# A change to a kernel

A Trainium2 kernel in raw Bass for eight cores. Each change is traced through the code before it is run; then its result is given, and at the end why.

## The inputs

From the reference program:

~~~python
kernel_name = 'mk_xattn_ffn_d2_seqx_r8_77def8'
~~~

The reference program's inputs, by name, type and shape, before any split over the cores:

~~~text
x: float32 [4, 512, 128]
ctx_1024: float32 [4, 32, 128]
mask_BxS2_bk0: bool [4, 32]
L0_xattn_qkv_w: float32 [384, 128]
L0_xattn_qkv_b: float32 [384]
L0_xattn_sa_out_w: float32 [128, 128]
L0_xattn_sa_out_b: float32 [128]
L0_xattn_in_proj_w: float32 [384, 128]
L0_xattn_in_proj_b: float32 [384]
L0_xattn_mha_out_w: float32 [128, 128]
L0_xattn_mha_out_b: float32 [128]
L0_xattn_lin1_w: float32 [512, 128]
L0_xattn_lin1_b: float32 [512]
L0_xattn_lin2_w: float32 [128, 512]
L0_xattn_lin2_b: float32 [128]
L0_xattn_ln1_g: float32 [128]
L0_xattn_ln1_b: float32 [128]
L0_xattn_ln2_g: float32 [128]
L0_xattn_ln2_b: float32 [128]
L0_xattn_ln3_g: float32 [128]
L0_xattn_ln3_b: float32 [128]
L0_ffn_gate_w: float32 [128, 8]
L0_ffn_gate_b: float32 [8]
L0_ffn_w1: float32 [8, 128, 128]
L0_ffn_b1: float32 [8, 128]
L0_ffn_w2: float32 [8, 128, 128]
L0_ffn_b2: float32 [8, 128]
L1_xattn_ln_x_w: float32 [128]
L1_xattn_ln_x_b: float32 [128]
L1_xattn_ln_l_w: float32 [128]
L1_xattn_ln_l_b: float32 [128]
L1_xattn_Wq: float32 [128, 512]
L1_xattn_Wkv: float32 [128, 1024]
L1_xattn_q_scale: float32 [64]
L1_xattn_k_scale: float32 [64]
L1_xattn_Wo: float32 [512, 128]
L1_xattn_ln_o_w: float32 [128]
L1_xattn_ln_o_b: float32 [128]
L1_ffn_gate_weight: float32 [32, 128]
L1_ffn_e_score_correction_bias: float32 [32]
L1_ffn_experts_gate_up: float32 [32, 128, 128]
L1_ffn_experts_down: float32 [32, 128, 64]
L1_ffn_shared_gate_w: float32 [128, 128]
L1_ffn_shared_up_w: float32 [128, 128]
L1_ffn_shared_down_w: float32 [128, 128]
~~~

## The kernel

This version passes the check below. Parts that the changes do not touch are left out, as marked.

~~~python
from contextlib import ExitStack
import concourse.bass as bass
from concourse import mybir
F32, F16, U8 = mybir.dt.float32, mybir.dt.float16, mybir.dt.uint8
ALU = mybir.AluOpType
ACT = mybir.ActivationFunctionType
AX = mybir.AxisListType
P = 128
CORES, B, S, M = 8, 4, 512, 32
HALVES = CORES // B
SH = S // HALVES
NT = SH // P
KT = S // P
H0, D0 = 8, 16
FF = 512
FC = FF // P
# ... lines 17 to 20 left out
HG = P // M
# ... lines 22 to 29 left out
EPS = 1e-5
# ... lines 31 to 35 left out
WS = 2.0 ** 10
AS = 2.0 ** 6
DS = 1.0 / (WS * AS)
QS = 2.0 ** 8
KS = 2.0 ** 5
PARTS = 2
# ... lines 42 to 60 stand in the diff
ITEMS = [("ctx", 0, 0)] + [("own", h, kp) for kp in range(KT // 2) for h in range(H1)]
FIRST_ITEMS = 1 + H1
LAG = 2
OF_GROUP = [[n for n, i in enumerate(ITEMS) if i[0] == "own" and i[1] // HG == g] for g in range(GROUPS)]
GROUP_START, GROUP_END = [z[0] for z in OF_GROUP], [z[-1] for z in OF_GROUP]
DV = D1 + 1
SLOTS = 3
SIM_BANK = [n % 2 if n < FIRST_ITEMS else n % 3 for n in range(len(ITEMS))]
def last_user(slots, n):
# ... lines 70 to 99 stand in the diff
    late.down/2 late.gate_up/11 late.weigh/4 late.down/3 late.gate_up/12 late.weigh/5 late.down/4 late.gate_up/13
    late.weigh/6 late.down/5 late.gate_up/14 late.weigh/7 late.down/6 late.gate_up/15 late.weigh/8 late.down/7
    late.gate_up/16 late.weigh/9 late.down/8 late.weigh/10 late.down/9 late.weigh/11 late.down/10 late.weigh/12
    late.down/11 late.weigh/13 late.down/12 late.weigh/14 late.weigh/15 late.turned late.down/13 late.ffn_back
"""
def steps(text):
    out = []
    for word in text.split():
        stream, step = word.split(".")
        name, *k = step.split("/")
        k = tuple(int(z) for z in k)
        of = {"own": OWN, "other": OTHER, "late": LATE, "set": SETUP}[stream]
# ... lines 112 to 118 stand in the diff
def offsets(cols):
    at, out = 0, {}
    for name, n in cols:
        out[name] = (at, n)
        at += n
    return out
def named(step):
    return step if isinstance(step, tuple) else (step, 0)
def two_layer_kernel(nc, x, ctx_in, ctxT_in, mask, slabs_in, rows, b2_in, sel0_in, sel1_in, out):
    with ExitStack() as stack:
        def sb(name, shape, dt=F32):
            return stack.enter_context(nc.sbuf_tensor("s_" + name, shape, dt))
        def sem(name):
            return stack.enter_context(nc.semaphore(name))
        def per_half(name):
            return [sem(f"{name}_{s}") for s in ("own", "other")]
        def per_stream(name):
            return [sem(f"{name}_{s}") for s in ("own", "other", "late")]
# ... lines 137 to 140 left out
        nrm = sb("nrm", [P, 3, SH])
        feat = sb("feat", [P, 3, SH])
        stat = sb("stat", [P, 3, NT, 6])
        mv = sb("mv", [P, 3, NT, 2])
        ve, rstd = sb("ve", [P, 3, NT]), sb("rstd", [P, 3, NT])
# ... lines 146 to 183 left out
        slab = [gbuf[:, PIECE:] if s is SLAB_G else sb("slab%d" % k, [P, width(s)])[:, :] for k, s in enumerate(SLABS)]
        RW = sb("RW", [P, width(ROWS)])
        where = {name: slab[k][:, at:at + n] for k, s in enumerate(SLABS) for name, (at, n) in offsets(s).items()}
        row = {name: RW[:, at:at + n] for name, (at, n) in offsets(ROWS).items()}
        def W(name, k=None, n=P):
            return where[name] if k is None else where[name][:, k * n:(k + 1) * n]
        def piece16(piece, part):
            _, _, _, cols = PIECES[piece]
            at = 2 * PIECE * piece + part * cols
            return gbuf[:, :].bitcast(F16)[:, at:at + cols]
# ... lines 194 to 198 left out
        ident = W("ident")
        id16 = sb("id16", [P, P], F16)
        b2 = sb("b2", [PARTS * E0, P])
        b2p, b2_low = sb("b2p", [P, P], F16), sb("b2_low", [PARTS * E0, P], F16)
        sel0 = sb("sel0", [P, E0 * P], F16)
# ... lines 204 to 221 stand in the diff
        kc16 = arow[:, 0, :].bitcast(F16).rearrange("p (h d) -> p h d", h=H1)
        kc = sb("kc", [P, H1, P], F16)
        q16 = sb("q16", [P, NT, H1, 2 * D1], F16)
        fu_homes = [slab[IN_E][:, :], hT[:, :, :, :].rearrange("p h j s -> p (h j s)"),
# ... lines 226 to 232 left out
        shift, mb = sb("shift", [P, 1]), sb("mb", [P, 1])
        PS = stack.enter_context(nc.psum_tensor("PS", [P, 8, 512], F32))
        TR, RS, SA, SB_ = 0, 1, 2, 3
        def bank(hf, which):
            return PS[:, 4 * hf + which, :]
        TURNED_K = [(RS, TR), (SA, SB_)]
        PROBS = [SB_, SA]
        HIDDEN = [SA, SB_, TR, RS]
        EXPERT, EXPERT_OUT = [SA, TR], [RS, SB_]
        SIM = [bank(0, SA), bank(0, SB_), bank(1, SA)]
        PV = [[bank(g, RS), bank(g, TR)] for g in range(GROUPS)]
        OUT_TURN, LAST_TURN = bank(1, SB_), [bank(1, SB_), bank(1, SA)]
        WO_PS = [bank(0, RS), bank(0, TR)]
        GATE_PS, UP_PS = [bank(0, SA), bank(0, SB_)], [bank(0, RS), bank(1, TR)]
# ... lines 247 to 251 left out
        def out_turn(g, t, q):
            return LAST_TURN[t][:, q * P:(q + 1) * P] if g == GROUPS - 1 else both(OUT_TURN, q)[:, t * P:(t + 1) * P]
        x_loaded = per_half("x_loaded")
# ... lines 255 to 262 stand in the diff
            "qkv0_psum", "qk0_ready", "vp_ready", "id_ready", "b2_ready", "shift_ready"))
        ctx1_psum, kc_copied, ssc_ready, rnc_ready, kc16_ready, kc_ready, vc_ready, vc_ones, vt_ones = (
            sem(n) for n in ("ctx1_psum", "kc_copied", "ssc_ready", "rnc_ready", "kc16_ready", "kc_ready",
                             "vc_ready", "vc_ones", "vt_ones"))
# ... lines 267 to 273 stand in the diff
        split_ready = sem("split_ready")
        xb_ready, prod_psum = per_half("xb_ready"), per_stream("prod_psum")
        attn0_psum, attn0_dve, attn0_act = (per_half(n) for n in (
# ... lines 277 to 279 left out
        EXPED, PT0_READY, PT1_READY = 1, 2, 3
        GATE, WEIGHTS = 1, 2
        lin1_psum, hid_act, hid_dve = per_half("lin1_psum"), per_half("hid_act"), per_half("hid_dve")
        gate_psum = per_stream("gate_psum")
        comb_ready, combT_ready = sem("comb_ready"), sem("combT_ready")
        h_psum, relu_ready, down_done, gate_read, summed = (per_half(n) for n in (
            "h_psum", "relu_ready", "down_done", "gate_read", "summed"))
        k_psum, sqk_ready, ssk_ready, rnk_ready, k_scaled, k_high, k_low, kT_psum, kA_ready, v_psum, v_ready = (
            per_half(n) for n in ("k_psum", "sqk_ready", "ssk_ready", "rnk_ready", "k_scaled", "k_high", "k_low",
                                  "kT_psum", "kA_ready", "v_psum", "v_ready"))
        q_psum, sqq_ready, ssq_ready, rnq_ready, q_used, q_high, q_low, qT_psum, qT_ready, qB_ready = (
            sem(n) for n in (
            "q_psum", "sqq_ready", "ssq_ready", "rnq_ready", "q_used", "q_high", "q_low", "qT_psum", "qT_ready",
                             "qB_ready"))
        sim_psum, exp_done, pv_done, group_psum, arow_ready, aT_psum, aT_ready, sig_ready = (sem(n) for n in (
            "sim_psum", "exp_done", "pv_done", "group_psum", "arow_ready", "aT_psum", "aT_ready", "sig_ready"))
        lno_ready, b2_split, idle_ready = (sem(n) for n in ("lno_ready", "b2_split", "idle_ready"))
        g_psum, u_psum, w1_psum, silu_ready, u_copied, early_gated, u_gated, act_ready, ffn_psum, y_ready = (
            sem(n) for n in ("g_psum", "u_psum", "w1_psum", "silu_ready", "u_copied", "early_gated", "u_gated",
# ... lines 299 to 305 stand in the diff
        def up_free(p):
            return (u_copied, p + 1) if p < EARLY else (u_gated, p - EARLY + 1)
        block = stack.enter_context(nc.Block())
        def tile(t):
            return slice(t * P, (t + 1) * P)
        @block.sync
        def _(sp):
# ... lines 313 to 318 stand in the diff
            for k in (IN_K, IN_F, IN_E):
                sp.dma_start(slab[k], slabs_in[k]).then_inc(slab_in[k], 16)
            sp.wait_ge(zeroed, 2)
            sp.dma_start(sel0[0:PARTS * E0, :], sel0_in).then_inc(small_in, 16)
            sp.dma_start(b2[:, :], b2_in).then_inc(small_in, 16)
            sp.dma_start(maskb[:, :], mask).then_inc(small_in, 16)
            sp.dma_start(slab[IN_G], slabs_in[IN_G]).then_inc(slab_in[IN_G], 16)
            sp.dma_start(sel1[0:PARTS * E1, :], sel1_in).then_inc(small_in, 16)
            sp.dma_start(slab[IN_D], slabs_in[IN_D]).then_inc(slab_in[IN_D], 16)
            sp.wait_ge(b2_split, 1)
            sp.dma_start(b2p[E0:PARTS * E0, :], b2_low[E0:PARTS * E0, :]).then_inc(b2_ready, 16)
            for t in range(NT):
                sp.wait_ge(y_ready, t + 1)
                sp.dma_start(out.rearrange("(p t) f -> p t f", p=P)[:, t, :], Y[:, tile(t)]).then_inc(stored, 16)
            sp.wait_ge(stored, NT * 16)
        SMALL_IN = 64
# ... lines 335 to 344 stand in the diff
                    last = nc.tensor.transpose(to[:, h, :], src[:, h, :], id16[:, :])
                return last
            def mm3(dst, stat_parts, mov_parts):
                mm(dst, stat_parts[0], mov_parts[0], start=True, stop=False)
                mm(dst, stat_parts[0], mov_parts[1], start=False, stop=False)
# ... lines 350 to 368 stand in the diff
                    mm(bank(1, SA)[:, 0:M], W("wkT"), ctxT[:, :], start=True, stop=True)
                    mm(bank(1, SA)[:, M:2 * M], W("wvT"), ctxT[:, :], start=True, stop=True).then_inc(kv0_psum, 1)
                elif name == "ctx_turn":
                    pe.wait_ge(slab_in[IN_I], 16)
                    pe.wait_ge(ctx_nrm_ready, 1)
# ... lines 374 to 435 stand in the diff
                    if h == OTHER:
                        pe.wait_ge(vc_ready, 1)
                    for g in range(2):
# ... lines 439 to 442 left out
                elif name == "ca":
                    pe.wait_ge(vp_ready, 1)
                    rows_product([feat[:, h, :]] + [both(pT[:, h, :], g) for g in range(2)],
# ... lines 446 to 465 stand in the diff
                elif name == "gate0":
                    pe.wait_ge(feat_ready[h], 4)
                    for t in range(NT):
# ... lines 469 to 471 left out
                elif name == "hidden":
                    if k == 0:
                        pe.wait_ge(slab_in[IN_E], 16)
                    if k >= 2:
                        pe.wait_ge(relu_ready[h], k - 1)
                    mm(one(bank(h, EXPERT[k % 2])), W("w1", k), feat[:, h, :], start=True, stop=True).then_inc(h_psum[h], 1)
                elif name == "out":
# ... lines 479 to 485 left out
                    dst = bank(h, EXPERT_OUT[k % 2])
# ... lines 487 to 494 left out
                elif name in ("k_rows", "v_rows", "q_rows"):
                    nm, done = {"k_rows": ("Wk", k_psum[h]), "v_rows": ("Wv", v_psum[h]), "q_rows": ("Wq", q_psum)}[name]
                    pe.wait_ge(feat_ready[h], 5)
                    for t in range(NT):
                        if name == "v_rows":
                            pe.wait_ge(k_scaled[h], t + 1)
                        dst = bank(h, (RS, TR)[t] if name == "q_rows" else (SA, SB_)[t])
# ... lines 502 to 549 left out
            def late(step):
                name, k = named(step)
                if name == "attn":
# ... lines 553 to 565 left out
                    if k < len(ITEMS):
# ... lines 567 to 570 left out
                        for j in range(2):
                            dst = both(SIM[SIM_BANK[k]], j)
# ... lines 573 to 601 left out
                elif name == "comb1_turn":
                    pe.wait_ge(comb_ready, 1)
                    dst = bank(0, TR).bitcast(F16)
# ... lines 605 to 647 left out
        def _(act):
            def copy(dst, src, scale=1.0):
                return nc.scalar.activation(dst, src, ACT.Copy, scale=scale)
            def affine(dst, src, scale, bias):
                return nc.scalar.activation(dst, src, ACT.Identity, bias=bias, scale=scale)
            def set_up(name, piece=None):
                if name == "ctx_turn":
                    act.wait_ge(slab_in[IN_A], 16)
                    act.wait_ge(ctxT_psum, 1)
                    src = bank(0, SB_)[:, 0:M].unsqueeze(1).broadcast_to([P, HG, M])
                    affine(ctx_nT[:, :, :], src, W("lnx_w"), W("lnx_b")).then_inc(ctx_feat, 1)
# ... lines 659 to 665 stand in the diff
                    copy(kcf, bank(1, SA)).then_inc(kc_copied, 1)
# ... lines 667 to 678 stand in the diff
                    act.wait_ge(nrmT_psum[h], 1)
                    copy(feat[:, h, :], bank(h, TR)[:, 0:SH]).then_inc(feat_ready[h], 1)
                elif name in ("n1_turn", "n2_turn"):
                    n = 2 if name == "n1_turn" else 3
# ... lines 683 to 689 stand in the diff
                elif name == "probs_turn":
                    act.wait_ge(attn0_psum[h], TURNED)
                    for g in range(2):
                        copy(both(pT[:, h, :], g), one(bank(h, PROBS[g]))).then_inc(attn0_act[h], 1)
                elif name == "lin1":
                    for j in range(0, FC, 2):
                        act.wait_ge(lin1_psum[h], j + 1)
                        nc.scalar.activation(hT[:, h, j, :], one(bank(h, HIDDEN[j])), ACT.Relu,
                                             bias=W("lin1_b")[:, j:j + 1]).then_inc(hid_act[h], 1)
                elif name == "y_turn":
                    act.wait_ge(nrmT_psum[h], 4)
                    copy(feat[:, h, :], bank(h, TR)[:, 0:SH]).then_inc(feat_ready[h], 1)
                elif name == "hidden":
# ... lines 703 to 705 left out
                    nc.scalar.activation(er[:, h, k % 2, :], one(bank(h, EXPERT[k % 2])), ACT.Relu,
                                         bias=W("b1")[:, k:k + 1]).then_inc(relu_ready[h], 1)
# ... lines 708 to 724 left out
                elif name == "v_rows":
                    for t in range(NT):
                        act.wait_ge(v_psum[h], t + 1)
                        src = bank(h, (SA, SB_)[t]).rearrange("p (h d) -> p h d", d=D1)
# ... lines 729 to 747 left out
            def late(step):
                name, k = named(step)
                if name == "attn":
                    if k < len(ITEMS):
# ... lines 752 to 757 left out
                        else:
# ... lines 759 to 763 left out
                            for j in range(2):
                                hf, t = divmod(2 * kp + j, NT)
                                last = nc.scalar.activation(both(pr[:, k % SLOTS, :], j), both(SIM[SIM_BANK[k]], j), ACT.Exp,
                                                            bias=shift[:, :], scale=rnk[:, hf, t, hd:hd + 1])
# ... lines 768 to 773 left out
                elif name == "z_turn":
                    act.wait_ge(nrmT_psum[LATE], 1)
                    copy(feat[:, LATE, :], bank(1, TR)[:, 0:SH]).then_inc(feat_ready[LATE], 1)
                    copy(xh[:, :], bank(1, TR)[:, 0:SH], AS).then_inc(feat_ready[LATE], 1)
# ... lines 778 to 781 left out
                elif name == "comb1_turn":
                    act.wait_ge(gate_psum[LATE], WEIGHTS)
                    copy(comb1T[0:PARTS * E1, :], bank(0, TR).bitcast(F16)[0:PARTS * E1, 0:SH]).then_inc(combT_ready, 1)
                elif name == "gate_up":
# ... lines 786 to 789 left out
                    if k < EARLY:
                        act.wait_ge(u_psum, k + 1)
                        copy(fu_copy[:, k % 2, :], one(UP_PS[k % 2]), DS).then_inc(u_copied, 1)
                elif name == "turned":
# ... lines 794 to 801 stand in the diff
                elif stream == LATE:
                    late(step)
                else:
                    half(stream, step)
        @block.gpsimd
        def _(pool):
            g = nc.gpsimd
            steps = [0]
            def then(ins):
                steps[0] += 1
                ins.then_inc(pool_step, 1)
                pool.wait_ge(pool_step, steps[0])
# ... lines 814 to 817 left out
            def set_up(name, piece=None):
                if name == "ctx_stats":
                    pool.wait_ge(ctx_stats, 1)
                    g.tensor_tensor(crstd[:, :], cve[:, :], mhalf[0:M, 0:1], ALU.pow).then_inc(ctx_rstd, 1)
                    pool.wait_ge(ctx_rstd, 1)
                elif name == "context_kv":
                    pool.wait_ge(rows_in, 16)
                    g.tensor_tensor(qks[:, :], row["q_scale"], row["k_scale"], ALU.mult).then_inc(qks_ready, 1)
                elif name == "value_out":
                    g.tensor_copy(vc[:, :, D1:DV], W("own_group").unsqueeze(2)).then_inc(vc_ones, 1)
                elif name == "ctx_unit":
# ... lines 829 to 831 left out
                    g.tensor_tensor(rnc[:, :], nnc[:, :], W("own_group"), ALU.mult).then_inc(rnc_ready, 1)
                elif name == "ctx_scaled":
# ... lines 834 to 838 left out
                    g.tensor_tensor(k3, k3, qks[:, :].unsqueeze(1).broadcast_to([P, H1, D1]), ALU.mult)\
                        .then_inc(kcf_ready, 1)
                elif name == "b2_parts":
# ... lines 842 to 851 stand in the diff
            def rsqrt_var(s, n):
                pool.wait_ge(stats_ready[s], n)
                g.tensor_tensor(rstd[:, s, :], ve[:, s, :], mhalf[:, 0:NT], ALU.pow).then_inc(rstd_ready[s], 1)
            def half(h, step):
# ... lines 856 to 859 left out
                if name == "n1_norm":
                    pool.wait_ge(rows_in, 16)
# ... lines 862 to 864 left out
                elif name == "k_norm":
                    for t in range(NT):
                        pool.wait_ge(ssk_ready[h], t + 1)
                        then(g.tensor_tensor(nnk[:, h, t, :], ssk[:, h, t, :], mhalf[:, :], ALU.pow))
                        g.tensor_scalar(rnk[:, h, t, :], nnk[:, h, t, :], 1.0 / L2_EPS, SIM_SCALE / (QS * KS),
                                        ALU.min, ALU.mult).then_inc(rnk_ready[h], 1)
# ... lines 871 to 876 left out
            def late(step):
# ... lines 878 to 885 left out
                    rsqrt_var(LATE, 2)
                elif name == "gate_up" and k < EARLY:
                    pool.wait_ge(u_copied, k + 1)
# ... lines 889 to 896 stand in the diff
            g.memset(b2p[:, :], 0.0)
            g.memset(comb1T[:, :], 0.0)
            g.memset(sel1[:, :], 0.0).then_inc(zeroed, 1)
# ... lines 900 to 911 left out
        def _(dve):
# ... lines 913 to 915 left out
            def then(ins):
                steps[0] += 1
                ins.then_inc(dve_step, 1)
                dve.wait_ge(dve_step, steps[0])
# ... lines 920 to 923 left out
            def swap_halves(dst, src):
                v.tensor_copy(dst[0:D1], src[D1:P])
                return v.tensor_copy(dst[D1:P], src[0:D1])
# ... lines 927 to 935 stand in the diff
                    v.tensor_copy(id16[:, :], ident).then_inc(id_ready, 1)
                elif name == "ctx_stats":
                    dve.wait_ge(ctx_in_sb, 32)
                    then(v.bn_stats(cstat[:, :], ctx_rows[:, :]))
                    then(v.bn_aggr(cmv[:, :], cstat[:, :]))
                    v.tensor_scalar(cve[:, :], cmv[:, 1:2], EPS, None, ALU.add).then_inc(ctx_stats, 1)
                elif name == "fold_w":
# ... lines 943 to 982 stand in the diff
                elif name == "ctx_unit":
                    dve.wait_ge(kc_copied, 1)
                    v.tensor_reduce(ssc[:, :], heads(sqc), AX.X, ALU.add).then_inc(ssc_ready, 1)
                elif name == "ctx_halves":
# ... lines 987 to 996 stand in the diff
                elif name == "shift":
                    dve.wait_ge(small_in, SMALL_IN)
                    dve.wait_ge(qks_ready, 1)
# ... lines 1000 to 1003 left out
                    v.tensor_scalar(mb[:, :], mb[:, :], shift[:, :], None, ALU.add).then_inc(shift_ready, 1)
# ... lines 1005 to 1009 left out
            def spread(s, twice=False):
                for t in range(NT):
                    last = v.bn_aggr(mv[:, s, t, :], stat[:, s, t, :])
                then(last)
                gain, add = (1.0 + EPS, EPS * EPS) if twice else (1.0, EPS)
                v.tensor_scalar(ve[:, s, :], mv[:, s, :, 1], gain, add, ALU.mult, ALU.add).then_inc(stats_ready[s], 1)
# ... lines 1016 to 1024 stand in the diff
                                                  ALU.subtract, ALU.mult)
                then(last)
            def add_normalised(s, n, to):
# ... lines 1028 to 1032 left out
            def product_stats(h, n):
                dve.wait_ge(prod_psum[h], n)
# ... lines 1035 to 1043 left out
            def half(h, step):
# ... lines 1045 to 1047 left out
                    stats(h, X0[:, h, :])
                elif name == "x_norm":
                    normalise(h, 1, X0[:, h, :])
                elif name == "fold":
# ... lines 1052 to 1058 stand in the diff
                    v.tensor_tensor(sc[:, h, :].rearrange("p (g m) -> p g m", m=M), s3,
                                    hmax[:, h, :].unsqueeze(2).broadcast_to([P, NT * H0, M]), ALU.subtract)\
                        .then_inc(attn0_dve[h], 1)
                elif name == "probs":
                    dve.wait_ge(attn0_act[h], EXPED)
# ... lines 1064 to 1072 left out
                elif name == "lin1":
                    for j in range(1, FC, 2):
                        dve.wait_ge(lin1_psum[h], j + 1)
                        v.tensor_scalar(hT[:, h, j, :], one(bank(h, HIDDEN[j])), W("lin1_b")[:, j:j + 1], 0.0,
                                        ALU.add, ALU.max).then_inc(hid_dve[h], 1)
# ... lines 1078 to 1142 left out
            def late(step):
# ... lines 1144 to 1222 left out
def kernel(**inputs):
# ... lines 1224 to 1255 left out
    for nm, m in (("gateT", gu[:, :I1]), ("upT", gu[:, I1:])):
# ... lines 1257 to 1266 left out
    shared = {
        **{"slab%d" % k: np.concatenate([part[n] for n, _ in s], axis=1) for k, s in enumerate(SLABS)},
        "rows": np.concatenate([a[across[n]] for n, _ in ROWS])[None], "b2": np.tile(a["L0_ffn_b2"], (PARTS, 1)),
# ... lines 1270 to 1272 left out
    for c in range(CORES):
        b, own = divmod(c, HALVES)
# ... lines 1275 to 1286 left out
~~~

## The check

Each version is built for the chip and then run in the instruction-level simulator with its race detector on. The run must end, and the outputs must be finite and agree with the reference within bounds. A version can fail by a data race, a semaphore race, a deadlock, NaN or inf, wrong values, a read of memory that it has not written, or a refusal by the build. The simulator fills memory that was never written with NaN and refuses most reads of bytes that still belong to an earlier tile. The race detector takes semaphore waits and drains, with what follows from them, as order. Queue order serves between TensorE's matmuls and transposes, except in the row-tile case below; on another engine it does not order a compute instruction's write after an earlier compute instruction's read, whatever the distance. It also counts as data races, when nothing orders them, two engines on one PSUM bank and 32-partition quadrant, reads included; two matmuls from different row tiles of one tiling mode into one bank and quadrant; and two Pool instructions in which different Q7 cores both read or both write the same 16 partitions, the cores being counted from each operand's start partition. A wait on an engine's compute instruction covers its earlier compute instructions. Most reads of SBUF or PSUM bytes last written under another tensor's name are refused, padding included.

## Change 1, to the kernel above

~~~diff
--- before.py
+++ after.py
@@ -42,19 +42,20 @@
 QUAD = 32
 OWN, OTHER, LATE, SETUP = 0, 1, 2, 3
 SLAB_I = [("ident", P)]
+SLAB_B = [("sa_bv", 1), ("sa_wv", P), ("sa_oT", P)]
 SLAB_A = [("head_of_row", H0), ("own_group", H1),
-          ("sa_bv", 1), ("ln1_g", 1), ("ln1_b", 1), ("bq", 1), ("bk", 1), ("bv", 1),
+          ("ln1_g", 1), ("ln1_b", 1), ("bq", 1), ("bk", 1), ("bv", 1),
           ("ln2_g", 1), ("ln2_b", 1), ("lnl_w", 1), ("lnl_b", 1), ("lin1_b", FC), ("b1", E0),
           ("lnx_w", 1), ("lnx_b", 1),
-          ("sa_wv", P), ("sa_oT", P), ("wq", P), ("wkT", P), ("wvT", P), ("mha_oT", P)]
+          ("wq", P), ("wkT", P), ("wvT", P), ("mha_oT", P)]
 SLAB_F = [("lin1T", FF), ("lin2T", FC * P), ("gate_w", E0)]
 SLAB_E = [("w1", E0 * P), ("w2", E0 * P)]
 SLAB_K = [("Wk", INNER), ("Wv", INNER), ("Wq", INNER)]
 PIECE = 512
 SLAB_G = [(nm + str(k), PIECE) for k in range(EP * P // PIECE) for nm in ("gateT", "upT")] + [("shared", 2 * P)]
 SLAB_D = [("Wo", PAIRS * P), ("route_wT", E1), ("downT", EP * P), ("sh_downT", P)]
-SLABS = [SLAB_I, SLAB_A, SLAB_K, SLAB_F, SLAB_E, SLAB_G, SLAB_D]
-IN_I, IN_A, IN_K, IN_F, IN_E, IN_G, IN_D = range(len(SLABS))
+SLABS = [SLAB_I, SLAB_B, SLAB_A, SLAB_K, SLAB_F, SLAB_E, SLAB_G, SLAB_D]
+IN_I, IN_B, IN_A, IN_K, IN_F, IN_E, IN_G, IN_D = range(len(SLABS))
 ROWS = [("sa_b", P), ("mha_b", P), ("lin2_b", P), ("ln3_g", P), ("ln3_b", P), ("lno_w", P), ("lno_b", P),
         ("gate_b", E0), ("route_b", E1), ("q_scale", D1), ("k_scale", D1)]
 PIECES = [(nm, IN_G, 0, n) for nm, n in SLAB_G]
@@ -70,30 +71,29 @@
     return max((m for m in range(n) if slots[m] == slots[n]), default=None)
 EARLY = 8
 BY_WEIGHT = 13
-SPINS = [12, 4, 3, 4, 3, 6, 5, 2, 16]
+SPINS = [8, 3, 2, 2, 2, 6, 2, 16]
 AHEAD = 4
 ROUTE_STEPS = 4
 ORDER_TEXT = """
-    set.spin/0 own.x_stats other.x_stats set.fold_w own.x_norm other.x_norm set.fold_bias set.spin/1 own.x_turn set.context_kv other.x_turn
-    set.ctx_stats own.fold other.fold own.n1_norm set.query_keys set.spin/2 set.ctx_norm set.bias_halves set.consts own.n1_turn
-    set.ctx_turn set.value_out own.scores other.n1_norm set.ctx_rows1 set.ctx_unit own.probs other.n1_turn
-    set.spin/3 other.scores set.spin/4 other.probs own.probs_turn set.ctx_scaled own.ca own.n2_norm set.ctx_halves
-    other.probs_turn other.ca own.n2_turn own.lin1 other.n2_norm own.lin2 set.ctx_turn1
-    own.n3_norm other.n2_turn set.b2_parts own.y_norm set.spin/5 other.lin1 set.spin/6 set.shift own.y_turn
-    set.spin/7
-    own.gate0 own.hidden/0 own.hidden/1 other.lin2 own.out/0 own.hidden/2 own.out/1 own.hidden/3 set.split/0 other.n3_norm
-    own.out/2 own.hidden/4 own.out/3 other.y_norm own.hidden/5 set.split/1 own.out/4 other.y_turn own.hidden/6
-    own.out/5 other.gate0 own.hidden/7 set.split/2 own.out/6 other.hidden/0 own.out/7 other.hidden/1 own.moe_back
-    other.out/0 other.hidden/2 other.out/1 other.hidden/3 set.split/3 own.lat_norm other.out/2 own.lat_turn
-    other.hidden/4 other.out/3 own.q_rows other.hidden/5 set.split/4 own.k_rows other.out/4 own.k_high/0 other.hidden/6
+    set.spin/0 own.x_stats set.fold_w set.fold_bias set.spin/1 own.x_norm set.ctx_stats other.x_stats own.x_turn own.fold
+    set.context_kv set.spin/2 own.n1_norm set.query_keys other.x_norm own.n1_turn other.x_turn set.context_v set.ctx_norm
+    own.scores own.centre set.ctx_turn own.exp other.fold set.value_out set.ctx_rows1 own.probs other.n1_norm set.value_add
+    set.spin/3 own.probs_turn other.n1_turn set.ctx_vc own.ca other.scores set.ctx_unit own.n2_norm other.centre own.n2_turn
+    set.spin/4 own.lin1 other.exp set.ctx_scaled other.probs set.ctx_halves own.lin2 other.probs_turn own.n3_norm other.ca
+    set.ctx_turn1 set.spin/5 own.y_norm other.n2_norm set.b2_parts set.shift own.y_turn set.spin/6
+    own.gate0 own.hidden/0 other.n2_turn own.hidden/1 own.out/0 own.hidden/2 other.lin1 own.out/1 own.hidden/3
+    own.out/2 other.lin2 own.hidden/4 own.out/3 other.n3_norm own.hidden/5 own.out/4 other.y_norm own.hidden/6
+    own.out/5 other.y_turn own.hidden/7 own.out/6 other.gate0 other.hidden/0 own.out/7 other.hidden/1 own.moe_back
+    other.out/0 other.hidden/2 other.out/1 other.hidden/3 own.lat_norm other.out/2 own.lat_turn
+    other.hidden/4 other.out/3 own.q_rows other.hidden/5 own.k_rows other.out/4 own.k_high/0 other.hidden/6
     own.k_low/0 own.k_high/1 own.q_unit/0 other.out/5 own.q_unit/1 own.k_low/1 other.hidden/7 own.k_turn/0
     own.k_turn/1 own.q_low/0 own.q_low/1 own.k_norm other.out/6 own.q_turn/0 own.q_turn/1 own.v_rows
-    other.out/7 other.moe_back late.attn/0 other.lat_norm late.attn/1 other.lat_turn late.attn/2 late.attn/3
+    other.out/7 other.moe_back late.attn/0 other.lat_norm late.attn/1 other.lat_turn late.attn/2 set.split/0 late.attn/3
     other.k_rows other.k_high/0 other.k_low/0 other.k_high/1 late.attn/4 late.attn/5 other.k_norm other.k_low/1
-    other.v_rows late.attn/6 set.split/5 other.k_turn/0 other.k_turn/1 late.attn/7 late.attn/8 late.attn/9
-    set.split/6 late.attn/10 late.attn/11 late.attn/12 set.split/7 late.attn/13 late.attn/14 set.split/8
-    late.attn/15 late.attn/16 late.attn/17
-    late.wo_first late.attn/18 late.wo set.spin/8 late.no_norm late.z_norm late.z_turn
+    other.v_rows late.attn/6 set.split/1 other.k_turn/0 other.k_turn/1 late.attn/7 set.split/2 late.attn/8 late.attn/9
+    set.split/3 late.attn/10 late.attn/11 set.split/4 late.attn/12 set.split/5 late.attn/13 set.split/6 late.attn/14
+    set.split/7 late.attn/15 set.split/8 late.attn/16 late.attn/17
+    late.wo_first late.attn/18 late.wo set.spin/7 late.no_norm late.z_norm late.z_turn
     late.route late.pick/0 late.gate_up/0 late.pick/1 late.gate_up/1 late.gate_up/2 late.gate_up/3 late.pick/2
     late.pick/3 late.gate_up/4 late.gate_up/5 late.gate_up/6 late.comb1_turn late.gate_up/7 late.weigh/0
     late.gate_up/8 late.weigh/1 late.down/0 late.gate_up/9 late.weigh/2 late.down/1 late.gate_up/10 late.weigh/3
@@ -112,7 +112,6 @@
         out.append((of, (name, *k) if k or of == SETUP else name))
     return out
 ORDER = steps(ORDER_TEXT)
-BY_VECTOR = 5
 SPLIT_ORDER = [step[1] for stream, step in ORDER if stream == SETUP and step[0] == "split"]
 def width(cols):
     return sum(n for _, n in cols)
@@ -204,18 +203,14 @@
         sel1 = sb("sel1", [P, EP * P], F16)
         maskb = sb("maskb", [P, 1], U8)
         mhalf = sb("mhalf", [P, H1])
-        ones = sb("ones", [P, P], F16)
-        bias_rows = sb("bias_rows", [P, 2 * P + H0 * M], F16)
-        FOLD_B, LIN2_B, QUERY_B = bias_rows[:, 0:P], bias_rows[:, P:2 * P], bias_rows[:, 2 * P:]
+        one_row, sa_row, fold_b = sb("one_row", [1, P]), sb("sa_row", [1, P]), sb("fold_b", [P, P])
         foldT = sb("foldT", [P, P])
-        fold_row = sb("fold_row", [1, P])
         ctx_rows, ctxT = sb("ctx_rows", [M, P]), sb("ctxT", [P, M])
         cstat, cmv, cve, crstd = (sb(n, [M, w]) for n, w in (("cstat", 6), ("cmv", 2), ("cve", 1), ("crstd", 1)))
         ctx_nrm, ctx_nT = sb("ctx_nrm", [M, P]), sb("ctx_nT", [P, HG, M])
         kT0, vT0 = sb("kT0", [P, M]), sb("vT0", [P, M])
         Kb, Vb = sb("Kb", [P, H0 * M]), sb("Vb", [P, H0 * M])
         QK = sb("QK", [P, H0 * M])
-        qb_row = sb("qb_row", [1, H0 * M])
         Vp = sb("Vp", [P, 2, P])
         ssc, nnc, rnc = sb("ssc", [P, H1]), sb("nnc", [P, H1]), sb("rnc", [P, H1])
         sqc, kcf = (aT[:, k * PAIRS // 2:(k + 1) * PAIRS // 2, :].rearrange("p a s -> p (a s)") for k in range(2))
@@ -255,8 +250,8 @@
         ctx_in_sb, small_in, rows_in = sem("ctx_in_sb"), sem("small_in"), sem("rows_in")
         slab_in = [sem("slab_in%d" % k) for k in range(len(SLABS))]
         stored = sem("stored")
-        fold_psum, foldT_ready, fold_row_ready = (sem(n) for n in (
-            "fold_psum", "foldT_ready", "fold_row_ready"))
+        fold_psum, foldT_ready, fold_b_ready, sa_row_in = (sem(n) for n in (
+            "fold_psum", "foldT_ready", "fold_b_ready", "sa_row_in"))
         ctx_stats, ctx_rstd, ctx_nrm_ready, ctxT_psum, ctx_feat, kv0_psum, kvb_ready = (sem(n) for n in (
             "ctx_stats", "ctx_rstd", "ctx_nrm_ready", "ctxT_psum", "ctx_feat", "kv0_psum", "kvb_ready"))
         qkv_psum, qk_ready, vp_ready, id_ready, b2_ready, shift_ready = (sem(n) for n in (
@@ -267,7 +262,7 @@
         FOLD_W, FOLD_ROW = 1, 2
         KEYS0, VALUES0 = 1, 2
         KEYS1, VALUES1, KEYS1_TURNED = 1, 2, 3
-        high_done, high_dve, low_done_g = (sem(n) for n in ("high_done", "high_dve", "low_done_g"))
+        high_dve, low_done_g = (sem(n) for n in ("high_dve", "low_done_g"))
         dve_step, pool_step = sem("dve_step"), sem("pool_step")
         stats_ready, rstd_ready, nrm_ready, nrmT_psum, feat_ready = (per_stream(n) for n in (
             "stats_ready", "rstd_ready", "nrm_ready", "nrmT_psum", "feat_ready"))
@@ -299,7 +294,7 @@
                              "act_ready", "ffn_psum", "y_ready"))
         yT_ready, ffn_rows = sem("yT_ready"), sem("ffn_rows")
         pv_first = sem("pv_first")
-        qb_ready, lin2_b_ready, zeroed = sem("qb_ready"), sem("lin2_b_ready"), sem("zeroed")
+        zeroed = sem("zeroed")
         qks_ready, kcf_ready, kc_high = sem("qks_ready"), sem("kcf_ready"), sem("kc_high")
         def gated_plane(p):
             return (early_gated, p + 1) if p < EARLY else (u_gated, p - EARLY + 1)
@@ -313,6 +308,7 @@
             def rows_of(dram):
                 return dram.rearrange("(p t) f -> p (t f)", p=P)
             sp.dma_start(X0[:, OWN, :], rows_of(x[OWN])).then_inc(x_loaded[OWN], 16)
+            sp.dma_start(slab[IN_B], slabs_in[IN_B]).then_inc(slab_in[IN_B], 16)
             sp.dma_start(slab[IN_A], slabs_in[IN_A]).then_inc(slab_in[IN_A], 16)
             sp.dma_start(X0[:, OTHER, :], rows_of(x[OTHER])).then_inc(x_loaded[OTHER], 16)
             sp.dma_start(RW[:, :], rows[0, :].partition_broadcast(P)).then_inc(rows_in, 16)
@@ -335,10 +331,6 @@
         @block.tensor
         def _(pe):
             mm = nc.tensor.matmul
-            def turn(dst, src):
-                for t in range(NT):
-                    last = nc.tensor.transpose(dst[:, tile(t)], src[:, tile(t)], ident)
-                return last
             def turn16(dst, src):
                 to = dst.bitcast(F16).rearrange("p (h k) -> p h k", k=P)
                 for h in range(H1):
@@ -350,19 +342,19 @@
                 return mm(dst, stat_parts[1], mov_parts[0], start=False, stop=True)
             def set_up(name, k=0):
                 if name == "spin":
-                    to = {5: bank(0, SA), 6: bank(0, SA), 7: bank(0, SA), 8: bank(1, RS)}.get(k, bank(0, SB_))
+                    to = {3: bank(0, TR), 5: bank(0, SA), 6: bank(0, SA), 7: bank(1, RS)}.get(k, bank(0, SB_))
                     if k == 0:
                         pe.wait_ge(idle_ready, 1)
-                    if k == 3:
-                        pe.wait_ge(ctx_feat, 1)
                     for _ in range(SPINS[k]):
                         mm(to, idle_src[:, 0:P], idle_src[:, :], start=True, stop=True)
                 elif name == "fold_w":
-                    pe.wait_ge(slab_in[IN_A], 16)
+                    pe.wait_ge(slab_in[IN_B], 16)
                     mm(bank(1, RS)[:, 0:P], W("sa_wv"), W("sa_oT"), start=True, stop=True).then_inc(fold_psum, 1)
                 elif name == "fold_bias":
-                    pe.wait_ge(slab_in[IN_A], 16)
-                    mm(bank(1, SB_)[0:1, 0:P], W("sa_bv"), W("sa_oT"), start=True, stop=True).then_inc(fold_psum, 1)
+                    pe.wait_ge(sa_row_in, 16)
+                    pe.wait_ge(zeroed, 1)
+                    mm(bank(1, SB_)[:, 0:P], W("sa_bv").broadcast_to([P, P]), W("sa_oT"), start=True, stop=False)
+                    mm(bank(1, SB_)[:, 0:P], one_row[:, :], sa_row[:, :], start=False, stop=True).then_inc(fold_psum, 1)
                 elif name == "context_kv":
                     pe.wait_ge(slab_in[IN_A], 16)
                     pe.wait_ge(ctx_in_sb, 32)
@@ -374,62 +366,61 @@
                     nc.tensor.transpose(bank(0, SB_)[:, 0:M], ctx_nrm[:, :], ident[0:M, 0:M]).then_inc(ctxT_psum, 1)
                 elif name == "query_keys":
                     pe.wait_ge(kvb_ready, KEYS0)
-                    mm(bank(0, SA)[:, 0:H0 * M], W("wq"), Kb[:, :], start=True, stop=True)
-                    mm(bank(1, SA)[0:1, 0:H0 * M], W("bq"), Kb[:, :], start=True, stop=True).then_inc(qkv_psum, 1)
+                    mm(bank(0, SA)[:, 0:H0 * M], W("wq"), Kb[:, :], start=True, stop=True).then_inc(qkv_psum, 1)
                 elif name == "value_out":
                     pe.wait_ge(kvb_ready, VALUES0)
-                    pe.wait_ge(fold_row_ready, 1)
                     for g in range(2):
-                        last = mm(bank(1, SB_)[:, tile(g)], Vb[:, tile(g)], W("mha_oT"), start=True, stop=True)
+                        last = mm(bank(0, RS)[:, tile(g)], Vb[:, tile(g)], W("mha_oT"), start=True, stop=True)
                     last.then_inc(qkv_psum, 1)
                 elif name == "ctx_rows1":
                     pe.wait_ge(slab_in[IN_K], 16)
                     pe.wait_ge(ctx_feat, 1)
                     src = ctx_nT[:, :, :].rearrange("p j m -> p (j m)")
-                    pe.wait_ge(qk_ready, 2)
                     mm(bank(1, SA), src, W("Wk"), start=True, stop=True).then_inc(ctx1_psum, 1)
-                    pe.wait_ge(vp_ready, 1)
                     mm(bank(1, SB_), src, W("Wv"), start=True, stop=True).then_inc(ctx1_psum, 1)
                 elif name == "ctx_turn1":
                     pe.wait_ge(id_ready, 1)
                     pe.wait_ge(kc16_ready, 1)
-                    pe.wait_ge(attn0_act[OTHER], PT1_READY)
-                    turn16(bank(1, SA), kc16).then_inc(ctx1_psum, 1)
+                    pe.wait_ge(feat_ready[OTHER], 2)
+                    turn16(bank(1, TR), kc16).then_inc(ctx1_psum, 1)
             def half(h, step):
                 name, k = named(step)
                 def to_feat(n):
-                    pe.wait_ge(nrm_ready[h], n)
-                    turn(bank(h, TR), nrm[:, h, :]).then_inc(nrmT_psum[h], 1)
+                    for t in range(NT):
+                        pe.wait_ge(nrm_ready[h], NT * (n - 1) + t + 1)
+                        last = nc.tensor.transpose(bank(h, TR)[:, tile(t)], nrm[:, h, tile(t)], ident)
+                    last.then_inc(nrmT_psum[h], 1)
                 def rows_product(src, weights, ready, bias=None):
+                    if bias is not None:
+                        mm(bank(h, RS)[:, 0:SH].rearrange("p (t c) -> p t c", t=NT), ident,
+                           bias.unsqueeze(1).broadcast_to([P, NT, P]), start=True, stop=False)
                     for t in range(NT):
                         for j, (s, w) in enumerate(zip(src, weights)):
                             if t == 0:
                                 for r, value in ready.get(j, []):
                                     pe.wait_ge(r, value)
-                            last = mm(bank(h, RS)[:, tile(t)], s[:, tile(t)], w, start=(j == 0),
-                                      stop=(bias is None and j == len(src) - 1))
-                        if bias is not None:
-                            last = mm(bank(h, RS)[:, tile(t)], ones[:, :], bias, start=False, stop=True)
+                            last = mm(bank(h, RS)[:, tile(t)], s[:, tile(t)], w, start=(bias is None and j == 0),
+                                      stop=(j == len(src) - 1 and (bias is None or t == NT - 1)))
                     return last
                 if name == "x_turn":
                     pe.wait_ge(slab_in[IN_I], 16)
                     to_feat(1)
                 elif name == "fold":
-                    pe.wait_ge(fold_row_ready, 1)
-                    rows_product([feat[:, h, :]], [foldT[:, :]], {0: [(feat_ready[h], 1), (foldT_ready, 1)]},
-                                 FOLD_B).then_inc(prod_psum[h], 1)
+                    pe.wait_ge(fold_b_ready, 1)
+                    pe.wait_ge(foldT_ready, 1)
+                    rows_product([feat[:, h, :]], [foldT[:, :]], {0: [(feat_ready[h], 1)]}, fold_b[:, :]).then_inc(prod_psum[h], 1)
                 elif name == "n1_turn":
                     to_feat(2)
                 elif name == "scores":
-                    pe.wait_ge(feat_ready[h], 2)
                     pe.wait_ge(qk_ready, 1)
-                    pe.wait_ge(qb_ready, 1)
                     if h == OTHER:
                         pe.wait_ge(kc_copied, 2)
-                    for t in range(NT):
-                        dst = bank(h, SA)[:, t * H0 * M:(t + 1) * H0 * M]
-                        mm(dst, feat[:, h, tile(t)], QK[:, :], start=True, stop=False)
-                        last = mm(dst, ones[:, :], QUERY_B, start=False, stop=True)
+                    mm(bank(h, SA).rearrange("p (t c) -> p t c", t=NT), W("bq").broadcast_to([P, P]),
+                       Kb[:, :].unsqueeze(1).broadcast_to([P, NT, H0 * M]), start=True, stop=False)
+                    pe.wait_ge(feat_ready[h], 2)
+                    for t in range(NT):
+                        last = mm(bank(h, SA)[:, t * H0 * M:(t + 1) * H0 * M], feat[:, h, tile(t)], QK[:, :], start=False,
+                                  stop=(t == NT - 1))
                     last.then_inc(attn0_psum[h], 1)
                 elif name == "probs_turn":
                     pe.wait_ge(attn0_dve[h], PROBS_READY)
@@ -446,20 +437,20 @@
                                  [ident] + [Vp[:, g, :] for g in range(2)],
                                  {1: [(attn0_act[h], PT0_READY)], 2: [(attn0_act[h], PT1_READY)]}).then_inc(prod_psum[h], 1)
                 elif name == "n2_turn":
+                    if h == OTHER:
+                        pe.wait_ge(kc_ready, 1)
                     to_feat(3)
                 elif name == "lin1":
                     pe.wait_ge(feat_ready[h], 3)
                     pe.wait_ge(slab_in[IN_F], 16)
-                    if h == OTHER:
-                        pe.wait_ge(kc_ready, 1)
                     for j in range(FC):
                         mm(one(bank(h, HIDDEN[j])), W("lin1T", j), feat[:, h, :], start=True, stop=True)\
                             .then_inc(lin1_psum[h], 1)
                 elif name == "lin2":
-                    pe.wait_ge(lin2_b_ready, 1)
+                    pe.wait_ge(rows_in, 16)
                     rows_product([feat[:, h, :]] + [hT[:, h, j, :] for j in range(FC)],
                                  [ident] + [W("lin2T", j) for j in range(FC)],
-                                 {0: [(hid_dve[h], FC // 2)], 1: [(hid_act[h], FC // 2)]}, LIN2_B)\
+                                 {0: [(hid_dve[h], FC // 2)], 1: [(hid_act[h], FC // 2)]}, row["lin2_b"])\
                         .then_inc(prod_psum[h], 1)
                 elif name == "y_turn":
                     to_feat(4)
@@ -659,7 +650,12 @@
                 elif name == "query_keys":
                     act.wait_ge(qkv_psum, KEYS0)
                     copy(QK[:, :], bank(0, SA)[:, 0:H0 * M]).then_inc(qk_ready, 1)
-                    copy(qb_row[:, :], bank(1, SA)[0:1, 0:H0 * M]).then_inc(qk_ready, 1)
+                elif name == "fold_bias":
+                    act.wait_ge(fold_psum, FOLD_ROW)
+                    copy(fold_b[:, :], bank(1, SB_)[:, 0:P]).then_inc(fold_b_ready, 1)
+                elif name == "ctx_turn1":
+                    act.wait_ge(ctx1_psum, KEYS1_TURNED)
+                    copy(kc[:, :, :].rearrange("p h k -> p (h k)"), bank(1, TR).bitcast(F16)).then_inc(kc_ready, 1)
                 elif name == "ctx_rows1":
                     act.wait_ge(ctx1_psum, KEYS1)
                     nc.scalar.activation(sqc, bank(1, SA), ACT.Square).then_inc(kc_copied, 1)
@@ -667,12 +663,6 @@
                 elif name == "ctx_scaled":
                     act.wait_ge(kcf_ready, 1)
                     copy(kc16[:, :, 0:D1], kcf.rearrange("p (h d) -> p h d", d=D1)).then_inc(kc_high, 1)
-                elif name == "split" and piece < BY_VECTOR:
-                    nm, s, c0, cols = PIECES[piece]
-                    act.wait_ge(slab_in[s], 16)
-                    if piece > 0:
-                        act.wait_ge(low_done_g, piece)
-                    copy(piece16(piece, 0), W(nm)[:, c0:c0 + cols], WS).then_inc(high_done, 1)
             def half(h, step):
                 name, k = named(step)
                 if name == "x_turn":
@@ -683,7 +673,7 @@
                     act.wait_ge(nrmT_psum[h], n)
                     affine(feat[:, h, :], bank(h, TR)[:, 0:SH], W("ln%d_g" % (n - 1)), W("ln%d_b" % (n - 1)))\
                         .then_inc(feat_ready[h], 1)
-                elif name == "scores":
+                elif name == "exp":
                     act.wait_ge(attn0_dve[h], CENTRED)
                     nc.scalar.activation(sc[:, h, :], sc[:, h, :], ACT.Exp, scale=float(D0) ** -0.5)\
                         .then_inc(attn0_act[h], 1)
@@ -794,8 +784,9 @@
                     act.wait_ge(ffn_psum, BY_WEIGHT)
                     copy(yT, one(FFN_T)).then_inc(yT_ready, 1)
             act.dma_start(slab[IN_I], slabs_in[IN_I]).then_inc(slab_in[IN_I], 16)
+            act.dma_start(sa_row[:, :], rows[:, offsets(ROWS)["sa_b"][0]:offsets(ROWS)["sa_b"][0] + P]).then_inc(sa_row_in, 16)
+            act.dma_start(ctxT[:, :], ctxT_in).then_inc(ctx_in_sb, 16)
             act.dma_start(ctx_rows[:, :], ctx_in).then_inc(ctx_in_sb, 16)
-            act.dma_start(ctxT[:, :], ctxT_in).then_inc(ctx_in_sb, 16)
             for stream, step in ORDER:
                 if stream == SETUP:
                     set_up(*step)
@@ -842,10 +833,7 @@
                     g.memset(vt[:, :, :, D1:DV].rearrange("p t h d -> p (t h) d"), 1.0).then_inc(vt_ones, 1)
                 elif name == "split":
                     nm, _, _, _ = PIECES[piece]
-                    if piece < BY_VECTOR:
-                        pool.wait_ge(high_done, 1 + SPLIT_ORDER.index(piece))
-                    else:
-                        pool.wait_ge(high_dve, 1 + piece - BY_VECTOR)
+                    pool.wait_ge(high_dve, 1 + piece)
                     then(g.tensor_scalar(W(nm), W(nm), WS, 1.0, ALU.mult, ALU.mult))
                     g.tensor_tensor(piece16(piece, 1), W(nm), piece16(piece, 0), ALU.subtract)\
                         .then_inc(low_done_g, 1)
@@ -889,8 +877,7 @@
                     pool.wait_ge(silu_ready, k + 1)
                     g.tensor_tensor(fu(k), fg[:, k % 2, :], fu_copy[:, k % 2, :], ALU.mult)\
                         .then_inc(early_gated, 1)
-            g.memset(ones[:, :], 1.0)
-            g.memset(bias_rows[:, :], 0.0).then_inc(zeroed, 1)
+            g.memset(one_row[:, :], 1.0).then_inc(zeroed, 1)
             pool.wait_ge(zeroed, 1)
             then(g.memset(mhalf[:, :], -0.5))
             g.memset(sel0[:, :], 0.0)
@@ -927,9 +914,6 @@
             def two_parts(parts, value):
                 then(v.tensor_copy(parts[0], value))
                 return v.tensor_tensor(parts[1], value, parts[0], ALU.subtract)
-            def row_halves(dst, src):
-                then(v.tensor_copy(dst[0:1, :], src))
-                return v.tensor_tensor(dst[QUAD:QUAD + 1, :], src, dst[0:1, :], ALU.subtract)
             def set_up(name, piece=None):
                 if name == "consts":
                     dve.wait_ge(slab_in[IN_I], 16)
@@ -943,40 +927,27 @@
                     dve.wait_ge(slab_in[IN_I], 16)
                     dve.wait_ge(fold_psum, FOLD_W)
                     v.tensor_tensor(foldT[:, :], bank(1, RS)[:, 0:P], ident, ALU.add).then_inc(foldT_ready, 1)
-                elif name == "fold_bias":
-                    dve.wait_ge(fold_psum, FOLD_ROW)
-                    dve.wait_ge(rows_in, 16)
-                    dve.wait_ge(zeroed, 1)
-                    then(v.tensor_tensor(fold_row[:, :], bank(1, SB_)[0:1, 0:P], row["sa_b"][0:1, :], ALU.add))
-                    row_halves(FOLD_B, fold_row[:, :]).then_inc(fold_row_ready, 1)
-                elif name == "context_kv":
+                elif name in ("context_kv", "context_v"):
+                    first, bias, src, dst = (0, "bk", kT0, Kb) if name == "context_kv" else (M, "bv", vT0, Vb)
                     dve.wait_ge(kv0_psum, 1)
-                    v.tensor_scalar(kT0[:, :], bank(1, SA)[:, 0:M], W("bk"), None, ALU.add)
-                    then(v.tensor_scalar(vT0[:, :], bank(1, SA)[:, M:2 * M], W("bv"), None, ALU.add))
-                    own_head = W("head_of_row").unsqueeze(2).broadcast_to([P, H0, M])
-                    for src, dst in ((kT0, Kb), (vT0, Vb)):
-                        v.tensor_tensor(dst[:, :].rearrange("p (h m) -> p h m", m=M),
-                                        src[:, :].unsqueeze(1).broadcast_to([P, H0, M]), own_head, ALU.mult)\
-                            .then_inc(kvb_ready, 1)
+                    then(v.tensor_scalar(src[:, :], bank(1, SA)[:, first:first + M], W(bias), None, ALU.add))
+                    v.tensor_tensor(dst[:, :].rearrange("p (h m) -> p h m", m=M),
+                                    src[:, :].unsqueeze(1).broadcast_to([P, H0, M]),
+                                    W("head_of_row").unsqueeze(2).broadcast_to([P, H0, M]), ALU.mult).then_inc(kvb_ready, 1)
                 elif name == "ctx_norm":
                     dve.wait_ge(ctx_rstd, 1)
                     v.tensor_scalar(ctx_nrm[:, :], ctx_rows[:, :], cmv[:, 0:1], crstd[:, 0:1],
                                     ALU.subtract, ALU.mult).then_inc(ctx_nrm_ready, 1)
-                elif name == "bias_halves":
-                    dve.wait_ge(qk_ready, 2)
-                    row_halves(QUERY_B, qb_row[:, :]).then_inc(qb_ready, 1)
-                    dve.wait_ge(rows_in, 16)
-                    row_halves(LIN2_B, row["lin2_b"][0:1, :]).then_inc(lin2_b_ready, 1)
-                elif name == "value_out":
+                elif name == "value_add":
                     dve.wait_ge(qkv_psum, VALUES0)
                     dve.wait_ge(rows_in, 16)
                     v.scalar_tensor_tensor(Vp[:, :, :], row["mha_b"].unsqueeze(1).broadcast_to([P, 2, P]), 1.0 / H0,
-                                           bank(1, SB_)[:, 0:2 * P].rearrange("p (g c) -> p g c", c=P), ALU.mult, ALU.add)\
+                                           bank(0, RS)[:, 0:2 * P].rearrange("p (g c) -> p g c", c=P), ALU.mult, ALU.add)\
                         .then_inc(vp_ready, 1)
                 elif name == "b2_parts":
                     dve.wait_ge(small_in, SMALL_IN)
                     two_parts([b2p[0:PARTS * E0, :], b2_low[:, :]], b2[:, :]).then_inc(b2_split, 1)
-                elif name == "ctx_rows1":
+                elif name == "ctx_vc":
                     dve.wait_ge(ctx1_psum, VALUES1)
                     v.tensor_tensor(vc[:, :, 0:D1], heads(bank(1, SB_)), W("own_group").unsqueeze(2).broadcast_to(
                         [P, H1, D1]), ALU.mult).then_inc(vc_ready, 1)
@@ -987,10 +958,7 @@
                     dve.wait_ge(kc_high, 1)
                     v.tensor_tensor(kc16[:, :, D1:2 * D1], heads(kcf), kc16[:, :, 0:D1], ALU.subtract)\
                         .then_inc(kc16_ready, 1)
-                elif name == "ctx_turn1":
-                    dve.wait_ge(ctx1_psum, KEYS1_TURNED)
-                    v.tensor_copy(kc[:, :, :].rearrange("p h k -> p (h k)"), bank(1, SA).bitcast(F16)).then_inc(kc_ready, 1)
-                elif name == "split" and piece >= BY_VECTOR:
+                elif name == "split":
                     dve.wait_ge(slab_in[IN_G], 16)
                     dve.wait_ge(low_done_g, piece)
                     v.tensor_scalar(piece16(piece, 0), W(PIECES[piece][0]), WS, None, ALU.mult).then_inc(high_dve, 1)
@@ -1016,9 +984,8 @@
             def normalise(s, n, src):
                 dve.wait_ge(rstd_ready[s], n)
                 for t in range(NT):
-                    last = v.tensor_scalar(nrm[:, s, tile(t)], src[:, tile(t)], mv[:, s, t, 0:1], rstd[:, s, t:t + 1],
-                                           ALU.subtract, ALU.mult)
-                last.then_inc(nrm_ready[s], 1)
+                    v.tensor_scalar(nrm[:, s, tile(t)], src[:, tile(t)], mv[:, s, t, 0:1], rstd[:, s, t:t + 1],
+                                    ALU.subtract, ALU.mult).then_inc(nrm_ready[s], 1)
             def centre_gain(s, src, gain):
                 for t in range(NT):
                     last = v.scalar_tensor_tensor(nrm[:, s, tile(t)], src[:, tile(t)], mv[:, s, t, 0:1], gain,
@@ -1052,7 +1019,7 @@
                     product_stats(h, 1)
                 elif name == "n1_norm":
                     normalise(h, 2, bank(h, RS))
-                elif name == "scores":
+                elif name == "centre":
                     dve.wait_ge(attn0_psum[h], SCORES)
                     s3 = bank(h, SA).rearrange("p (g m) -> p g m", m=M)
                     then(v.tensor_reduce(hmax[:, h, :], s3, AX.X, ALU.max))
~~~

### Trace

1. The hunks, in the diff's order.
 - Slabs: `SLAB_B` takes `sa_bv`, `sa_wv`, `sa_oT` out of `SLAB_A`; the IN_ indices become eight.
 - `SPINS` has 8 entries; `ORDER_TEXT` is rewritten, with new steps `context_v`, `centre`, `exp`, `value_add`, `ctx_vc`; `BY_VECTOR` goes.
 - Buffers: `ones`, `bias_rows`, `fold_row`, `qb_row` go; `one_row`, `sa_row`, `fold_b` come.
 - Semaphores: `fold_b_ready`, `sa_row_in` come; `high_done`, `fold_row_ready`, `qb_ready`, `lin2_b_ready` go.
 - SP: a DMA for slab B.
 - PE: `turn` goes; spin banks, `fold_bias`, `query_keys`, `value_out` (now bank(0,RS)), `ctx_rows1`, `ctx_turn1` (now bank(1,TR)), `to_feat`, `rows_product`, `scores` and the waits of `n2_turn`/`lin1` change.
 - ACT: `fold_bias` and `ctx_turn1` copies arrive, split leaves, `scores` becomes `exp`, and a DMA for `sa_row` is added.
 - Pool: split waits on `high_dve` alone; `one_row` is memset.
 - DVE: bias halves go, `context_v` is split off, steps are renamed, and `nrm_ready` rises once per t.

2. Slab B. `slabs_in[IN_B]` comes from the same enumeration of `SLABS` as `slab%d` in `kernel`. `fold_w` waits `slab_in[IN_B]`. `W("sa_bv")` in `fold_bias` follows that wait on the same PE queue. The other users of slab A wait for it: `context_kv` has `pe.wait_ge(slab_in[IN_A], 16)`. DVE's `W("bk")` comes after `kv0_psum`, which follows that PE wait. It closes.

3. Is `fold_bias` legal and initialised? The stationary operand is [128,1] broadcast to [128,128], so each output row is sa_bv·sa_oT. The second product has K=1: `one_row` [1,128] and `sa_row` [1,128]. `sa_row` arrives by DMA with `sa_row_in` 16. `one_row` is memset with `zeroed` 1, and both are waited for. Only the first product has start, so the second adds. ACT reads bank(1,SB_) after `fold_psum` 2 and writes `fold_b`. SP's `zeroed` 2 is still reached through the sel1 memset.

4. `rows_product` with a bias. The identity product covers 2×128 columns with start=True, and all later ones have start=False. The Trainium skill's PSUM page says a matmul without `first_mm` adds where the bit is set, so both t halves add onto the bias. For `fold`, bank(1,RS) held the fold_w product until DVE read it, and `foldT_ready` is waited for first. For `lin2` the bias product now precedes the `hid_dve` wait of `ready[0]`, and lin1 j=3 used bank(h,RS), which DVE reads. Is there a race?
 `ready` is looked up inside the t loop, after the bias matmul. `HIDDEN = [SA, SB_, TR, RS]`, so j=3 is bank(h,RS). DVE's lin1 loop `range(1, FC, 2)` reads `one(bank(h, HIDDEN[3]))` and signals `hid_dve`. PE's `lin2` before the bias product has only `pe.wait_ge(rows_in, 16)`. Between `own.lin1` and `own.lin2` in the new order, PE has no step: `other.exp`, `ctx_scaled`, `other.probs`, `ctx_halves` are ACT, Pool and DVE work. So the bias product for own goes into bank(0,RS) right behind the j=3 product, while DVE's read is unordered against it. It would even destroy the hidden values. This is a data race with a PSUM bank conflict.

5. Is that race met on every schedule? The PE path is: lin1 j=3 written to bank(0,RS), `lin1_psum` 4, then `rows_in` (long satisfied), then a start=True write into bank(0,RS). DVE waits `lin1_psum[h]` ≥ 4 before its j=3 read. Nothing makes PE wait for that read, so no ordering exists. Whatever the timing, a detector working from waits sees the pair as unordered once both have run.

6. `scores`, own: bank(0,SA) was read by ACT for QK and `qk_ready` 1 is waited for. `Kb` was covered by KEYS0 in `query_keys`. For other, `kc_copied` 2 covers ACT's reads of bank(1,SA). The bias product spans 2×256=512 columns, one bank. It closes.

7. `value_out` into bank(0,RS): own.n1_norm reads that bank on DVE before `context_v`, which gives `kvb_ready` 2, the value PE waits for. `own.ca` overwrites the bank after `vp_ready`. `ctx_rows1` into bank(1,SA) follows the same `kvb_ready` 2, after `vT0` was read out. bank(1,SB_) was freed by `fold_b_ready`, waited for in own.fold. These close.

8. Spins. Index 3 goes to bank(0,TR), whose ACT read is covered by `feat_ready[OWN]` 2 in own.scores. Index 4 goes to bank(0,SB_), covered by PT0_READY in own.ca. Indices 0 to 7 all occur and `SPINS` has 8 entries.

9. `nrm_ready` counts. `to_feat(1)` waits for 1 and 2, `to_feat(2)` for 3 and 4, `to_feat(3)` for 5 and 6. The printed `normalise` gives two per call. The late PE transposes and the late norms are left out and are not judged.

10. The order list against the handlers. DVE still has `if name == "consts":` with `v.tensor_copy(id16[:, :], ident).then_inc(id_ready, 1)`. The old text had `set.bias_halves set.consts own.n1_turn`. The new text has `set.context_v set.ctx_norm` followed by `own.scores own.centre`, and `set.consts` stands in none of its lines. Who raises `id_ready`? No other printed line does, and Pool and ACT have no such increment. `ctx_turn1` on PE has `pe.wait_ge(id_ready, 1)`. The order does contain `set.ctx_turn1`, after other.ca, so PE would stop there for ever; ACT's `ctx1_psum` wait and everything after would stop too. `id16` would also be unwritten.

11. Which comes first? The lin2 bias product (step 46 or so of the order) runs on PE before `ctx_turn1`. DVE's j=3 read of bank(0,RS) also runs before the stall: DVE reaches own.lin1 after other.centre, which needs only other.scores. So both sides of the race execute before PE hangs, provided the detector reports on the fly. The hang is equally certain, unless a left-out DVE line issues `consts`; the passing version issued it through `ORDER`, so a second call is unlikely.

12. Splits: the pieces run in order 0 to 8. DVE's `low_done_g` piece and Pool's `high_dve` 1+piece alternate, and piece 0 needs nothing. It closes.

13. Weighing. Two faults stand: the unordered PE write against DVE's read in bank(0,RS) at own.lin2, and the never-raised `id_ready` at `ctx_turn1`. The race lies earlier in PE program order and both of its accesses run before the stall. It needs no unseen line, so the forecast is that the race is reported first, with the deadlock close behind it.

Verdict before the run: it fails with a data race (chance of passing: 2 in 100).

### Result

The version failed with a data race.

~~~text
PsumBankConflict: PSUM bank conflict (core 0): DVE READ(PS) and the earlier PE WRITE(PS) both use PSUM bank 1, partitions 0-31, and nothing orders them: the earlier instruction is PE instruction #65 and engine DVE is only synchronized with PE instructions through #64.
Prior Instruction I-182 :  PE Matmult wait:S[rows_in]>=16 out=[dt.float32@PS_set+512:[[4096, 128], [1, 256]]] in=[dt.float32@s_RW_set+256:[[1064, 128], [0, 2], [1, 128]], dt.float32@s_slab0_set:[[128, 128], [1, 128]]] start_tensor_calc=True stop_tensor_calc=False tile_size=(128, 128) tile_position=(0, 0) 
Current Instruction I-1465 : DVE TensorScalarPtr wait:S[lin1_psum_own]>=4 out=[dt.float32@s_hT_set+768:[[2048, 128], [1, 256]]] in=[dt.float32@PS_set+512:[[4096, 128], [1, 256]], dt.float32@s_slab2_set+28:[[551, 128], [1, 1]], 0] op0=AluOpType.add reverse0=False op1=AluOpType.max reverse1=False apply_transpose=False is_tensor_scalar_addr=False is_scalar_tensor_tensor=False is_tensor_tensor_scan=False negate_second_output=False  update:S[hid_dve_own]++1
~~~

## Why change 1 failed

Another version passed the same check. Against the failing version:

~~~diff
--- before.py
+++ after.py
@@ -78,7 +78,7 @@
     set.spin/0 own.x_stats set.fold_w set.fold_bias set.spin/1 own.x_norm set.ctx_stats other.x_stats own.x_turn own.fold
     set.context_kv set.spin/2 own.n1_norm set.query_keys other.x_norm own.n1_turn other.x_turn set.context_v set.ctx_norm
     own.scores own.centre set.ctx_turn own.exp other.fold set.value_out set.ctx_rows1 own.probs other.n1_norm set.value_add
-    set.spin/3 own.probs_turn other.n1_turn set.ctx_vc own.ca other.scores set.ctx_unit own.n2_norm other.centre own.n2_turn
+    set.consts set.spin/3 own.probs_turn other.n1_turn set.ctx_vc own.ca other.scores set.ctx_unit own.n2_norm other.centre own.n2_turn
     set.spin/4 own.lin1 other.exp set.ctx_scaled other.probs set.ctx_halves own.lin2 other.probs_turn own.n3_norm other.ca
     set.ctx_turn1 set.spin/5 own.y_norm other.n2_norm set.b2_parts set.shift own.y_turn set.spin/6
     own.gate0 own.hidden/0 other.n2_turn own.hidden/1 own.out/0 own.hidden/2 other.lin1 own.out/1 own.hidden/3
@@ -232,7 +232,7 @@
             return PS[:, 4 * hf + which, :]
         TURNED_K = [(RS, TR), (SA, SB_)]
         PROBS = [SB_, SA]
-        HIDDEN = [SA, SB_, TR, RS]
+        HIDDEN = [RS, SB_, SA, TR]
         EXPERT, EXPERT_OUT = [SA, TR], [RS, SB_]
         SIM = [bank(0, SA), bank(0, SB_), bank(1, SA)]
         PV = [[bank(g, RS), bank(g, TR)] for g in range(GROUPS)]
@@ -448,6 +448,7 @@
                             .then_inc(lin1_psum[h], 1)
                 elif name == "lin2":
                     pe.wait_ge(rows_in, 16)
+                    pe.wait_ge(hid_act[h], 1)
                     rows_product([feat[:, h, :]] + [hT[:, h, j, :] for j in range(FC)],
                                  [ident] + [W("lin2T", j) for j in range(FC)],
                                  {0: [(hid_dve[h], FC // 2)], 1: [(hid_act[h], FC // 2)]}, row["lin2_b"])\
~~~

The PE writes its bias product into a bank that the DVE still has to read. With `HIDDEN = [SA, SB_, TR, RS]`, `own.lin1` puts j=3 into bank(0,RS), which is PSUM bank 1. The DVE reads it in I-1465 after `lin1_psum` 4; that instruction writes hT at 768, the j=3 plane. The new `rows_product` issues the `ident` product with `start=True` before it looks up `ready`, so only `pe.wait_ge(rows_in, 16)` precedes I-182. That is PE #65, while the DVE is synchronized only through #64, and no PE wait covers the DVE's read. In the passing kernel RS also held j=3, but the first write to RS came after `hid_dve[h]` reached `FC // 2` = 2.

The deciding rule is the checker's: two engines on one bank and quadrant need an order. The message applies it.

The repair cures the fault. `HIDDEN = [RS, SB_, SA, TR]` puts j=0 in RS, which ACT reads first, and `pe.wait_ge(hid_act[h], 1)` holds the PE until that read is done.

A chip could be harmed too: the PSUM page says a same-bank overlap raises `PSUM_COLLISION` and gives colliding reads wrong data, and a late read would find the bias in place of the hidden values. This was not run on a chip.

The trace in hindsight. Step 4 decided it, and step 5 showed that no wait orders the pair. The message confirms the bank, the j=3 read and the `rows_in` wait. Step 11's position 46 for `own.lin2` recounts correctly, and its guess that the race is met before the stall at `ctx_turn1` is borne out.

Step 10's second fault, `id_ready` never raised because `set.consts` left the order, was not reached by this run; a hang there is not run. The passing version does not have it, since its order contains `set.consts` again. Step 9 left the late norms unjudged because those lines are left out. Step 11 allowed for a left-out DVE call of `consts`.

To carry over. When a bias product is moved to the front of an accumulation group, check that the waits which guarded the bank's first write now stand before the new first matmul, against every engine still reading that bank. When an order list is rewritten, check that each step whose semaphore is still waited for is still in the list.
